# A change to a kernel

A Trainium2 kernel in raw Bass. Each change is traced through the code before it is run; then its result is given, and at the end why.

## The inputs

The reference program's inputs, by name, type and shape:

~~~text
x: float32 [8, 1024, 128]
adj: int32 [1024, 1024]
L0_gnn_Wq: float32 [128, 128]
L0_gnn_bq: float32 [128]
L0_gnn_Wk: float32 [128, 128]
L0_gnn_bk: float32 [128]
L0_gnn_Wv: float32 [128, 128]
L0_gnn_bv: float32 [128]
L0_gnn_Wo: float32 [128, 128]
L0_gnn_bo: float32 [128]
L0_gnn_gamma: float32 [128]
L0_gnn_beta: float32 [128]
L0_ffn_gate_w: float32 [128, 8]
L0_ffn_gate_b: float32 [8]
L0_ffn_W1: float32 [8, 128, 256]
L0_ffn_b1: float32 [8, 256]
L0_ffn_W2: float32 [8, 256, 128]
L0_ffn_b2: float32 [8, 128]
~~~

## The kernel

This version passes the check below. Parts that the changes do not touch are left out, as marked.

~~~python
from contextlib import ExitStack
import concourse.bass as bass
from concourse import mybir
ALU = mybir.AluOpType
ACT = mybir.ActivationFunctionType
AX = mybir.AxisListType
F32 = mybir.dt.float32
F16 = mybir.dt.float16
BF16 = mybir.dt.bfloat16
I32 = mybir.dt.int32
U32 = mybir.dt.uint32
P = 128
WSCALE = 256.0
QKSCALE = 64.0
EPS = 1e-5
LIMIT = 10.0
RSQRT_MAGIC = float(0x5F3759DF - 0x400000)
NEWTON = 3
STAT_STEPS = 7 + 3 * NEWTON
def gnn_moe(nc, x, adj, Wq, bq, Wk, bk, Wv, bv, Wo, bo, gamma, beta, gate_w, gate_b, W1, b1, W2, b2, out):
    NB, N, D = x.shape
    T = N // P
    HEADS, DH = 4, 32
    E, _, HID = W1.shape
    KH = HID // P
    HALF = N // 2
    TH = T // 2
    STEPS = 2 * T
    STACKS = 8
    GROUP = 8
    TAIL = 4
    RING = 12
    SPREADS = 8
    DEPTH = 2
    LAG = 13
    SHUFFLED = 2
    PAIRS = E * (E - 1) // 2
    CAP = NB * N
    DUMMY = PAIRS * CAP
    ROW = D + 5
    SHIFT, RSTD, SHARES, TOKEN = D, D + 1, D + 2, D + 4
    BLOCKS = (NB - 1) * N // P + PAIRS - 1
    SET = 2 * T
    DENSE = NB // 2
    GATED = (range(0, 2), range(2, 4), range(5, 7), range(7, 8))
    TURNED = (0, 1, 2, 3, 5, DENSE, 6, 7)
    SOONER = TURNED[0:2]
    SETS = len(GATED)
    AHEAD = 8
    ROWS = 12
    COPIES = 8
    TWOS = [range(i, min(i + 2, BLOCKS)) for i in range(0, BLOCKS, 2)]
    assert D == P and HEADS * DH == D and N == 1024 and HALF == 512 and KH == 2 and E == 8
    QSCALE = float(DH) ** -0.5
    SCORE = QKSCALE * QKSCALE
    ctx = ExitStack()
    with ctx:
        def sb(name, shape, dt):
            return ctx.enter_context(nc.sbuf_tensor(name, shape, dt))
        def sem(name):
            return ctx.enter_context(nc.semaphore(name))
# ... lines 62 to 68 left out
        earlier = sb("earlier", [P, P], BF16)
# ... lines 70 to 103 left out
        def prob_at(s, u):
            r = s % 4
            part = w_mem[2 * r + u][:, :] if r < 2 else prob_ring[:, (2 * (r - 2) + u) * 2 * HALF:(2 * (r - 2) + u + 1) * 2 * HALF]
            return part.rearrange("p (h n) -> p h n", h=2)
        def mask_at(t):
            return prob_ring[:, t * HALF:(t + 1) * HALF].bitcast(BF16).rearrange("p (k q) -> p k q", k=T)
# ... lines 110 to 137 left out
        TILES = NB * T
# ... lines 139 to 148 left out
        region, before, amount, offset, start, column, steps = [take(1) for _ in range(7)]
# ... lines 150 to 172 left out
        def w1_slot(u):
            return (qk_hi, qk_lo)[u % COPIES // 4][:, u % 4, :]
        blk_hi, blk_lo = [v[:, :, :].rearrange("p a n -> p (a n)").rearrange("p (r n) -> p r n", r=AHEAD)
                          for v in (xT_hi, xT_lo)]
        score_ps = ctx.enter_context(nc.psum_tensor("score_ps", [P, 4, HALF], F32))
        sum_ps = ctx.enter_context(nc.psum_tensor("sum_ps", [P, 2, HALF], F32))
        side_ps = ctx.enter_context(nc.psum_tensor("side_ps", [P, 2, HALF], F32))
        den_ps = side_ps[:, 1, 0:HALF // 2]
        qk_dram = nc.dram_tensor("qk_dram", (4, P, N), F16, kind="Internal").ap()
        rinv_dram = nc.dram_tensor("rinv_dram", (2, P, HALF // 2), F32, kind="Internal").ap()
        b2_dram = nc.dram_tensor("b2_dram", (2, E * E, 2 * P), F16, kind="Internal").ap()
        rows_dram = nc.dram_tensor("rows_dram", (DUMMY + P, ROW), F32, kind="Internal").ap()
        def side(i):
            return side_ps[:, i, :]
        def x2T_at(c):
            return x2T_mem[c % 4 // 2][:, c % 2, :]
        def turned_at(c):
            return score_ps[:, c if c < 4 else 0, :]
        def logits_at(g):
            return side(0) if g == 0 else score_ps[:, 2, HALF // 2:HALF] if g is None else score_ps[:, 2, :]
        def turn_no(b):
            return 2 * TURNED.index(b)
        def all_z(k):
            return score_ps[:, 1 + 2 * k, :]
        def all_y(u):
            return (sum_ps[:, 1, :], side(1))[u % 2].rearrange("p (t d) -> p t d", t=TH)
        def all_kept(u):
            return rspread[:, u % SPREADS, :].rearrange("p (t d) -> p t d", t=TH)
        def table_at(i):
            return score_ps[:, 2 * i, :]
        def side_tiles(i):
            return side_ps[:, i, :].rearrange("p (t d) -> p t d", t=TH)
# ... lines 205 to 207 left out
        adj_loaded = [sem(f"adj_loaded{t}") for t in range(T)]
        ffn_w_loaded = sem("ffn_w_loaded")
        w1_loaded = sem("w1_loaded")
        all_hi_ready = sem("all_hi_ready")
# ... lines 212 to 218 left out
        all_y_done = sem("all_y_done")
        all_y_kept = sem("all_y_kept")
        all_added = sem("all_added")
        all_stored = sem("all_stored")
# ... lines 223 to 302 left out
        blk_turned = sem("blk_turned")
# ... lines 304 to 312 left out
        LAST = NB - 1
        SIZES = [GROUP] * (LAST * STEPS // GROUP) + [TAIL] * (STEPS // TAIL)
        STARTS = [sum(SIZES[:G]) for G in range(len(SIZES) + 1)]
        def group_of(g):
            G = [STARTS[G] <= g < STARTS[G + 1] for G in range(len(SIZES))].index(True)
            return G, g - STARTS[G]
        SPREAD_BY = (7, 8, 8, 11, 13, 15, 17, 18, 19, 20, 21, 22, 23, 24, 25, 26)
        CHUNK_BY = (5, 6, 7, 8, 10, 11, 13, 14, 16, 18, 19, 20, 21, 22, 23, 24)
# ... lines 321 to 325 left out
        STORED = (LAST * STEPS) // GROUP + T // TAIL
        def loaded(g):
            return g < STEPS * LAST + T and group_of(g)[1] >= SHUFFLED
        def shuffles_by(g):
            return sum(not loaded(n) for n in range(g + 1))
        CONSTS = 5 + 2 + GROUP + TAIL + 1
        MORE_CONSTS = E + (E - 2) + 6
        GATE_OPS = 27
        TABLE_OPS = 29
        BATCHES = (range(0, 1), range(1, 2), range(2, NB - 4), range(NB - 4, NB))
        EARLY = 4
        def wait(eng, s, value):
            if not isinstance(value, int) or value > 0:
                eng.wait_ge(s, value)
        def batches(body):
            for b in range(NB):
                body(b)
        def stacks_of(i):
            return ((qstack, (0, 0, 1, 1)), (kstack, (0, 1, 0, 1)))[i]
        out_rows = out.rearrange("b n d -> (b n) d")
        def x1_tiles(b):
            return x1_rows(b)[:, :, 0:D]
        def x1_rows(first, end=None):
            end = first + 1 if end is None else end
            return x1[:, first:end, :].rearrange("p b (t c) -> p (b t) c", c=ROW)
        block = ctx.enter_context(nc.Block())
        @block.sync
        def _(sp):
            def load_x(i):
                first, end = BATCHES[i].start, BATCHES[i].stop
                sp.dma_start(x1_rows(first, end)[:, :, 0:D],
                             x[first:end].rearrange("b (t p) d -> p (b t) d", p=P)).then_inc(x_loaded[i], 16)
# ... lines 358 to 423 left out
            for k in range(KH):
                sp.dma_start(w2_k[k][:, :].rearrange("p (e d) -> p e d", e=E),
                             W2.rearrange("e (k p) d -> k p e d", p=P)[k]).then_inc(ffn_w_loaded, 16)
            sp.wait_ge(res_ready, 2 * LAST)
            sp.dma_start(b2_raw, b2).then_inc(ffn_w_loaded, 16)
            sp.wait_ge(b2_ready, 1)
            for e in range(2):
# ... lines 431 to 442 left out
            def load_places(c):
                last = min(4 * c + 4, BLOCKS)
                sp.load(places[c % 2][0:2 * (last - 4 * c)], row_table[0:1, 8 * c:2 * last])
# ... lines 446 to 450 left out
            def load_b2(i):
                pair_at = sp.snap(places[i // 4 % 2][2 * (i % 4) + 1], min_val=0, max_val=E * E - 1)
                sp.dma_start(b2_ring[0:2, i % AHEAD, :],
                             b2_dram[:, bass.ds(pair_at, 1), :].rearrange("i o d -> i (o d)")).then_inc(b2_loaded[i % AHEAD], 16)
# ... lines 455 to 626 left out
        def _(act):
# ... lines 628 to 648 left out
            def post_y(n, tiles):
                if tiles[0] == 0:
                    act.wait_ge(shift2_ready, n + 1)
                for t in tiles:
                    ins = act.activation(res[:, n % 2, t, :], res[:, n % 2, t, :], ACT.Identity,
                                         bias=shift2[:, n % 2, t:t + 1], scale=rstd2[:, n % 2, t:t + 1])
                if tiles[-1] == TH - 1:
                    ins.then_inc(y_ready, 1)
            def xT_high(bb, c, bank=0):
                act.wait_ge(xT_done, 2 * bb + c + 1)
                act.activation(xT_hi[:, c, :], side(bank), ACT.Copy).then_inc(xT_hi_ready, 1)
# ... lines 660 to 714 left out
                    if first and EARLY + 2 * s < T:
                        limit_copy(EARLY + 2 * s)
                        limit_copy(EARLY + 2 * s + 1)
                    if s > DEPTH:
                        ctx_copy(b, s - DEPTH - 1)
                    elif not first:
                        ctx_copy(b - 1, s - DEPTH - 1 + STEPS)
                    if not last:
                        if s - first in (1, 2):
                            xT_high(b + 1, s - first - 1)
                        if s - first in (3, 4, 5, 6):
                            qk_high(b + 1, s - first - 3)
                        if s in (10, 11):
                            v_copy(b + 1, 1 - par, s - 10)
                    exp(b, s, 1)
                    if not last:
                        if s - first in (6, 8):
                            store_parts(b + 1, (s - first - 6) // 2)
                    if s == 0 and not first and not last:
                        prep_xn(b + 1, range(TH, T))
                    if s in (1, 2) and first:
                        prep_xn(b + 1, range((s - 1) * TH, s * TH))
                    if s == STEPS - 1 and b + 2 < NB:
                        prep_xn(b + 2, range(TH))
                    if s == 3 and not first and not second:
                        post_y(2 * b - 3, range(TH))
                    if s in (12, 13) and not first and not last:
                        post_y(2 * b - 2, (range(0, 2), range(2, TH))[s - 12])
                    if s in (8, 9, 10, 11) and last:
                        n = s - 8
                        x2(SOONER[n // 2], range(n % 2 * TH, n % 2 * TH + TH))
            batches(body)
            def x2T_copy(c):
                act.wait_ge(x2T_done, c + 1)
                if c == 0:
                    act.wait_ge(parts_stored[0], 32 * NB)
                    act.wait_ge(parts_stored[1], 32 * NB)
                wait(act, gate_done, c - 3)
                half = c - turn_no(DENSE)
                if half in (0, 1):
                    act.activation(xT_hi[:, half, :], turned_at(c), ACT.Copy).then_inc(all_hi_ready, 1)
                if half in (4, 5):
                    act.wait_ge(all_lo_ready, half - 3)
                act.activation(x2T_at(c), turned_at(c), ACT.Copy).then_inc(x2T_ready, 1)
            def gate_exponent(g):
                act.wait_ge(gate_dve, GATE_OPS * g + 3)
                own = z[:, 0:T * len(GATED[g]), :]
                act.activation(own, own, ACT.Exp).then_inc(gate_exp, 1)
            def all_exponent():
                act.wait_ge(all_gate, 3)
                own = all_share[:, :, :]
                act.activation(own, own, ACT.Exp).then_inc(all_exp, 1)
            def w1_high(k):
                if k == 0:
                    act.wait_ge(w1_loaded, 16 * KH)
                    act.wait_ge(ctx_done, STEPS * NB - 1)
                    act.wait_ge(den_added, STEPS * NB - 1)
                act.activation(w1_split[:, :, 0, k, :], w1_raw[k][:, :].rearrange("p (e n) -> p e n", e=E), ACT.Copy,
                               scale=WSCALE).then_inc(w1_hi_ready, 1)
            def turned(b):
                x2T_copy(turn_no(b))
                x2T_copy(turn_no(b) + 1)
            def all_gelu(u):
                wait(act, all_y_done, u - 1)
                for k in range(KH):
                    act.wait_ge(all_z_done, KH * u + k + 1)
                    act.activation(all_hid[:, u % 2, k, :], all_z(k), ACT.Gelu, bias=vec[:, k, u % E:u % E + 1],
                                   scale=1.0 / WSCALE).then_inc(all_gelu_done, 1)
            def all_out(u):
                act.wait_ge(all_y_done, u + 1)
                if u == 0:
                    act.wait_ge(chunk_added, STEPS * NB)
                wait(act, all_added, TH * (u - SPREADS + 1))
                act.activation(all_kept(u), all_y(u), ACT.Copy).then_inc(all_y_kept, 1)
            ctx_copy(LAST, STEPS - 3)
            turned(0)
            post_y(2 * LAST - 2, range(TH))
            ctx_copy(LAST, STEPS - 2)
            turned(1)
            gate_exponent(0)
            ctx_copy(LAST, STEPS - 1)
            x2(2, range(T))
            turned(2)
            x2(3, range(T))
            post_y(2 * LAST - 1, range(TH))
            turned(3)
            w1_high(0)
            w1_high(1)
            gate_exponent(1)
            x2(5, range(T))
            turned(5)
            x2(DENSE, range(T))
            turned(DENSE)
            x2(6, range(T))
            all_gelu(0)
            turned(6)
            all_gelu(1)
            all_out(0)
            gate_exponent(2)
            all_exponent()
            post_y(2 * LAST, range(TH))
            post_y(2 * LAST + 1, range(TH))
            for u in range(2, 6):
                all_gelu(u)
                all_out(u - 1)
            for half in range(2):
                x2(7, range(half * TH, half * TH + TH))
                all_gelu(6 + half)
                all_out(5 + half)
            turned(7)
            all_gelu(8)
            all_out(7)
            gate_exponent(3)
            for u in range(9, 2 * E):
                all_gelu(u)
                all_out(u - 1)
            all_out(2 * E - 1)
            def blk_high(j):
                r, n = TWOS[j].start % AHEAD, len(TWOS[j])
                act.wait_ge(blk_turned, j + 1)
                wait(act, z_done, 2 * (TWOS[j].stop - AHEAD))
                act.activation(blk_hi[:, r:r + n, :], side_tiles(j % 2)[:, 0:n, :], ACT.Copy).then_inc(blk_hi_ready, 1)
            experts = [[act.alloc_register(f"expert_{j}_{n}") for n in range(8)] for j in range(2)]
            def load_experts(c):
                last = min(4 * c + 4, BLOCKS)
                act.load(experts[c % 2][0:2 * (last - 4 * c)], act_table[0:1, 8 * c:2 * last])
            def gelu(i, e):
                u = 2 * i + e
                no = act.snap(experts[i // 4 % 2][2 * (i % 4) + e], min_val=0, max_val=E - 1)
                act.wait_ge(z_done, u + 1)
                wait(act, y_done, 2 * (i - 4) + e + 1)
                for k in range(KH):
                    ins = act.activation(hid[:, i % 4, e, k, :], score_ps[:, u % 4, k * P:k * P + P], ACT.Gelu,
                                         bias=vec[:, k, bass.ds(no, 1)], scale=1.0 / WSCALE)
                ins.then_inc(gelu_done, 1)
            act.wait_ge(table_ready, 2)
            load_experts(0)
            for j in range(2):
                blk_high(j)
            for j in range(len(TWOS)):
                if j % 2 == 0 and TWOS[j].start + 4 < BLOCKS:
                    load_experts(j // 2 + 1)
                for i in TWOS[j]:
                    gelu(i, 0)
                    gelu(i, 1)
                if j + 2 < len(TWOS):
                    blk_high(j + 2)
        @block.vector
        def _(dve):
            def rsqrt(part, bb, n, st, mean, sq, var_, y, shift, step, done):
                at = STAT_STEPS * bb
                if part == 0:
                    dve.wait_ge(step, at + 1)
                    dve.tensor_tensor(mean[:, 0:n], st[:, 0:n, 1], st[:, 0:n, 4], ALU.add)
                    dve.tensor_tensor(var_[:, 0:n], st[:, 0:n, 2], st[:, 0:n, 5], ALU.add)
                    dve.tensor_tensor(sq[:, 0:n], st[:, 0:n, 1], st[:, 0:n, 4], ALU.subtract).then_inc(step, 1)
                    dve.wait_ge(step, at + 2)
                    dve.tensor_tensor(sq[:, 0:n], sq[:, 0:n], sq[:, 0:n], ALU.mult).then_inc(step, 1)
                    dve.tensor_scalar(mean[:, 0:n], mean[:, 0:n], -0.5, None, ALU.mult)
                if part == 1:
                    dve.wait_ge(step, at + 3)
                    dve.scalar_tensor_tensor(out=var_[:, 0:n], in0=sq[:, 0:n], scalar=D / 4.0, in1=var_[:, 0:n],
                                             op0=ALU.mult, op1=ALU.add).then_inc(step, 1)
                    dve.wait_ge(step, at + 4)
                    dve.tensor_scalar(var_[:, 0:n], var_[:, 0:n], 0.5 / D, 0.5 * EPS, ALU.mult, ALU.add).then_inc(step, 1)
                if part == 2:
                    dve.wait_ge(step, at + 5)
                    dve.tensor_scalar(y[:, 0:n].bitcast(I32), var_[:, 0:n].bitcast(I32), 1, None,
                                      ALU.logical_shift_right).then_inc(step, 1)
                    dve.wait_ge(step, at + 6)
                    dve.tensor_scalar(y[:, 0:n].bitcast(I32), y[:, 0:n].bitcast(I32), -1.0, RSQRT_MAGIC,
                                      ALU.mult, ALU.add).then_inc(step, 1)
                if part >= 3:
                    i = part - 3
                    dve.wait_ge(step, at + 7 + 3 * i)
                    dve.tensor_tensor(sq[:, 0:n], y[:, 0:n], y[:, 0:n], ALU.mult).then_inc(step, 1)
                    dve.wait_ge(step, at + 8 + 3 * i)
                    dve.scalar_tensor_tensor(out=sq[:, 0:n], in0=sq[:, 0:n], scalar=-1.0, in1=var_[:, 0:n],
                                             op0=ALU.mult, op1=ALU.mult).then_inc(step, 1)
                    dve.wait_ge(step, at + 9 + 3 * i)
                    dve.scalar_tensor_tensor(out=y[:, 0:n], in0=sq[:, 0:n], scalar=1.5, in1=y[:, 0:n],
                                             op0=ALU.add, op1=ALU.mult).then_inc(step, 1)
                    if i == NEWTON - 1:
                        dve.wait_ge(step, at + STAT_STEPS)
                        dve.tensor_tensor(shift[:, 0:n], mean[:, 0:n], y[:, 0:n], ALU.mult).then_inc(done, 1)
            def batches_at(i):
                return BATCHES[3].start if i == 3 else 0
            def prep_stats(i, batches):
                dve.wait_ge(x_loaded[i], 16)
                for bb in batches:
                    for t in range(T):
                        ins = dve.bn_stats(stats[:, (bb - batches_at(i)) * T + t, :], x1_tiles(bb)[:, t, :])
                    ins.then_inc(norm_step, 1)
            def prep_moments(i, batches):
                for bb in batches:
                    dve.wait_ge(norm_step, STAT_STEPS + bb)
                    for t in range(T):
                        ins = dve.bn_aggr(x1_rows(bb)[:, t, SHIFT:SHIFT + 2], stats[:, (bb - batches_at(i)) * T + t, :])
                if batches[-1] == BATCHES[i][-1]:
                    ins.then_inc(moments_ready, 1)
            def prep_rsqrt():
                for part in range(6):
                    rsqrt(part, 0, T, stats[:, 0:T, :], mean, msq, var_e, rstd, shift, norm_step, shift_ready)
            def xT_low(bb, c, bank=0):
                dve.wait_ge(xT_hi_ready, 2 * bb + c + 1)
                dve.tensor_tensor(xT_lo[:, c, :], side(bank), xT_hi[:, c, :], ALU.subtract).then_inc(xT_lo_ready, 1)
            def qk_low(bb, i, bank=0):
                dve.wait_ge(qk_hi_ready, 4 * bb + i + 1)
                dve.scalar_tensor_tensor(out=qk_lo[:, i, :], in0=side(bank), scalar=qk_bias[:, i // 2:i // 2 + 1],
                                         in1=qk_hi[:, i, :], op0=ALU.add, op1=ALU.subtract).then_inc(qk_lo_ready, 1)
            def copy_consts():
                dve.wait_ge(consts_made, MORE_CONSTS - 1)
                dve.tensor_copy(token_no[:], xn[:, 2, 0, 0:TILES].bitcast(I32)).then_inc(zeros_made, 1)
                dve.tensor_copy(pair_no[:], xn[:, 2, 1, 0:PAIRS].bitcast(I32)).then_inc(zeros_made, 1)
                dve.tensor_copy(lane[:], xn[:, 2, 2, 0:1].bitcast(I32)).then_inc(zeros_made, 1)
# ... lines 930 to 939 left out
            def invert(G):
                dve.wait_ge(den_added, STARTS[G + 1])
                wait(dve, rinv_stored, 16 * min(G, STORED))
                wait(dve, rspread_ready, shuffles_by(STARTS[G] - 1) if G else 0)
                dve.reciprocal(rinv[:], den_ps).then_inc(rinv_ready, 1)
            def spread(b, s):
                g = STEPS * b + s
                G, j = group_of(g)
                if j == 0:
                    dve.wait_ge(rinv_ready, G + 1)
                wait(dve, chunk_added, g - SPREADS + 1)
                for c in range(2):
                    ins = dve.stream_shuffle(rspread[:, s % SPREADS, c * (HALF // 2):(c + 1) * (HALF // 2)], rinv[:],
                                             [2 * j + c] * DH)
                ins.then_inc(rspread_ready, 1)
# ... lines 955 to 1010 left out
            def stats_of(b):
                gate_stats(b, 0)
                gate_stats(b, 1)
                gate_moments(b)
# ... lines 1015 to 1063 left out
            def per_tile(v, n):
                return v[:, 0:n].rearrange("p (t o) -> p t o", o=1).to_broadcast([P, n, E])
            def per_expert(v, n):
                return v[:, :].rearrange("p (o e) -> p o e", o=1).to_broadcast([P, n, E])
            def gate_logits(g):
                at, n = GATE_OPS * g, T * len(GATED[g])
                own, largest = z[:, 0:n, :], total[:, 0:n]
                dve.wait_ge(gate_done, turn_no(GATED[g][-1]) + 2)
                dve.tensor_tensor(own, logits_at(g)[:, 0:n * E].rearrange("p (t e) -> p t e", e=E),
                                  per_expert(gate_b_bc, n), ALU.add).then_inc(gate_dve, 1)
                dve.wait_ge(gate_dve, at + 1)
                dve.tensor_reduce(largest, own, AX.X, ALU.max).then_inc(gate_dve, 1)
                dve.wait_ge(gate_dve, at + 2)
                dve.tensor_tensor(own, own, per_tile(total, n), ALU.subtract).then_inc(gate_dve, 1)
# ... lines 1078 to 1087 left out
            def gate_choice(g):
                at, n = GATE_OPS * g, T * len(GATED[g])
                exps, probs, others = z[:, 0:n, :], prob[:, 0:n, :], rest[:, 0:n, :]
                first, second, lower, higher, kept, swapped, three, pairs = [
                    v[:, 0:n] for v in (rank1, rank2, low, high, keep, swap, tri, pair)]
                dve.wait_ge(gate_exp, g + 1)
                dve.tensor_reduce(total[:, 0:n], exps, AX.X, ALU.add).then_inc(gate_dve, 1)
                dve.wait_ge(gate_dve, at + 4)
                dve.reciprocal(total[:, 0:n], total[:, 0:n]).then_inc(gate_dve, 1)
                dve.wait_ge(gate_dve, at + 5)
                dve.tensor_tensor(probs, exps, per_tile(total, n), ALU.mult).then_inc(gate_dve, 1)
                dve.wait_ge(gate_dve, at + 6)
                top(gate_dve, at + 6, n, probs, best, rank1)
                dve.tensor_tensor(others, per_expert(rank, n), per_tile(rank1, n), ALU.is_equal).then_inc(gate_dve, 1)
                dve.wait_ge(gate_dve, at + 11)
                dve.scalar_tensor_tensor(out=others, in0=others, scalar=-2.0, in1=probs, op0=ALU.mult,
                                         op1=ALU.add).then_inc(gate_dve, 1)
                dve.wait_ge(gate_dve, at + 12)
                top(gate_dve, at + 12, n, others, next_best, rank2)
                dve.tensor_tensor(lower, first, second, ALU.max)
                dve.tensor_tensor(higher, first, second, ALU.min)
                dve.tensor_tensor(kept, first, second, ALU.is_gt).then_inc(gate_dve, 1)
                dve.wait_ge(gate_dve, at + 17)
                dve.scalar_tensor_tensor(out=three, in0=lower, scalar=-3.0, in1=lower, op0=ALU.add, op1=ALU.mult)
                dve.tensor_scalar(swapped, kept, -1.0, 1.0, ALU.mult, ALU.add).then_inc(gate_dve, 1)
                dve.wait_ge(gate_dve, at + 18)
                wait(dve, slot_ready, g)
                dve.scalar_tensor_tensor(out=pairs, in0=three, scalar=0.5, in1=higher, op0=ALU.mult,
                                         op1=ALU.add).then_inc(gate_dve, 1)
                dve.wait_ge(gate_dve, at + 19)
                if g == 0:
                    dve.wait_ge(zeros_made, 5)
                wait(dve, prefix_done, g)
                dve.tensor_tensor(chosen[:, SET - n:SET, :], pair_no[:, :].rearrange("p (o r) -> p o r", o=1).to_broadcast([P, n, PAIRS]),
                                  pairs.rearrange("p (t o) -> p t o", o=1).to_broadcast([P, n, PAIRS]),
                                  ALU.is_equal).then_inc(gate_dve, 1)
                for v, (value, which) in enumerate(((best, kept), (next_best, swapped), (best, swapped), (next_best, kept))):
                    ins = dve.scalar_tensor_tensor(out=share[v][:, 0:n], in0=value[:, 0:n], scalar=1.0, in1=which, op0=ALU.mult,
                                                   op1=ALU.mult)
                ins.then_inc(gate_dve, 1)
                dve.wait_ge(gate_dve, at + 21)
                rows = x1_rows(GATED[g].start, GATED[g].stop)
                for v in range(2):
                    ins = dve.tensor_tensor(rows[:, :, SHARES + v], share[2 * v][:, 0:n], share[2 * v + 1][:, 0:n], ALU.add)
                ins.then_inc(shares_ready, 1)
            def gate_slots(g):
                at, n = GATE_OPS * g + 21, T * len(GATED[g])
                before_this = sum_ps[:, 0, 0:(SET + 1) * PAIRS].rearrange("p (t r) -> p t r", r=PAIRS)
                places, rows, pairs = place[:, 0:n, :], at_row[:, 0:n], pair[:, 0:n]
                dve.wait_ge(prefix_done, g + 1)
                dve.tensor_tensor(places, before_this[:, SET - n:SET, :],
                                  count.rearrange("p (o r) -> p o r", o=1).to_broadcast([P, n, PAIRS]),
                                  ALU.add).then_inc(gate_dve, 1)
                dve.wait_ge(gate_dve, at + 1)
                dve.tensor_tensor(count, before_this[:, SET, :], count, ALU.add).then_inc(gate_dve, 1)
                dve.tensor_tensor(places, places, chosen[:, SET - n:SET, :], ALU.mult).then_inc(gate_dve, 1)
                dve.wait_ge(gate_dve, at + 3)
                dve.tensor_reduce(rows, places, AX.X, ALU.add).then_inc(gate_dve, 1)
                dve.wait_ge(gate_dve, at + 4)
                dve.scalar_tensor_tensor(out=rows, in0=pairs, scalar=float(CAP), in1=rows, op0=ALU.mult,
                                         op1=ALU.add).then_inc(gate_dve, 1)
                dve.wait_ge(gate_dve, at + 5)
                dve.tensor_copy(slot[:, T * GATED[g].start:T * GATED[g].stop], rows).then_inc(gate_dve, 1)
                dve.wait_ge(gate_dve, at + 6)
                dve.tensor_copy(rows, pairs).then_inc(slot_ready, 1)
# ... lines 1153 to 1183 left out
            def all_low(half):
                c = turn_no(DENSE) + half
                dve.wait_ge(x2T_ready, c + 1)
                dve.wait_ge(all_hi_ready, half + 1)
                dve.tensor_tensor(xT_lo[:, half, :], x2T_at(c), xT_hi[:, half, :], ALU.subtract).then_inc(all_lo_ready, 1)
            def all_combine(units):
                for u in units:
                    half, e = u // E, u % E
                    dve.wait_ge(all_y_kept, u + 1)
                    if u == 0:
                        dve.wait_ge(all_shares, 1)
                    for t in range(TH):
                        if e:
                            dve.wait_ge(all_added, TH * (u - 1) + t + 1)
                        row = x1_tiles(DENSE)[:, half * TH + t, :]
                        dve.scalar_tensor_tensor(out=row, in0=all_kept(u)[:, t, :], scalar=all_share[:, half * TH + t, e:e + 1],
                                                 in1=row, op0=ALU.mult, op1=ALU.add).then_inc(all_added, 1)
            def w1_low(k):
                dve.wait_ge(w1_hi_ready, k + 1)
                dve.scalar_tensor_tensor(out=w1_split[:, :, 1, k, :], in0=w1_raw[k][:, :].rearrange("p (e n) -> p e n", e=E),
                                         scalar=WSCALE, in1=w1_split[:, :, 0, k, :], op0=ALU.mult,
                                         op1=ALU.subtract).then_inc(w1_split_ready, 1)
            def b2_parts():
                dve.tensor_scalar(b2_split[:, 0, :], b2_raw, WSCALE, None, ALU.mult).then_inc(b2_step, 1)
                dve.wait_ge(b2_step, 1)
                dve.scalar_tensor_tensor(out=b2_split[:, 1, :], in0=b2_raw, scalar=WSCALE, in1=b2_split[:, 0, :], op0=ALU.mult,
                                         op1=ALU.subtract).then_inc(b2_ready, 1)
            def table():
                def step(k):
                    dve.wait_ge(table_step, k)
                def summed(v, n):
                    return v[:, 16 - n:16 - n + PAIRS]
# ... lines 1216 to 1271 left out
                dve.tensor_scalar(pair_row, rows[:, 0, :], float(E), None, ALU.mult).then_inc(table_step, 1)
                dve.tensor_scalar(row_table.rearrange("p (n e) -> p e n", e=2)[:, 0, :], rows[:, 2, :], 1.0, None, ALU.mult)
                step(25)
                dve.scalar_tensor_tensor(out=row_table.rearrange("p (n e) -> p e n", e=2)[:, 1, :], in0=rows[:, 1, :], scalar=1.0,
                                         in1=pair_row, op0=ALU.mult, op1=ALU.add)
                for e in range(2):
                    dve.tensor_scalar(pe_table.rearrange("p (n e) -> p e n", e=2)[:, e, :], rows[:, e, :], float(P), None, ALU.mult)
                for e in range(2):
                    ins = dve.tensor_scalar(act_table.rearrange("p (n e) -> p e n", e=2)[:, e, :], rows[:, e, :], 1.0, None,
                                            ALU.mult)
                ins.then_inc(table_ready, 2)
                dve.wait_ge(valid_spread, 1)
                dve.tensor_scalar(barred, table_at(1)[:, 2 * P:3 * P], lane[:, 0:1], None,
                                  ALU.is_le).then_inc(table_step, 1)
                step(26)
                dve.scalar_tensor_tensor(out=barred, in0=table_at(1)[:, P:2 * P], scalar=lane[:, 0:1], in1=barred, op0=ALU.is_gt,
                                         op1=ALU.add).then_inc(table_step, 1)
                step(27)
                dve.tensor_scalar(barred, barred, float(2 * CAP), None, ALU.mult).then_inc(table_ready, 1)
            def blk_norm(i):
                row = blk[:, i % ROWS, :]
                dve.wait_ge(blk_loaded[i % ROWS], 16 * (i // ROWS + 1))
                wait(dve, blk_turned, (i - AHEAD) // 2 + 1)
                dve.tensor_scalar(blk_x2[:, i % AHEAD, :], row[:, 0:D], row[:, RSTD:RSTD + 1], row[:, SHIFT:SHIFT + 1], ALU.mult,
                                  ALU.add).then_inc(blk_normed, 1)
            def blk_low(j):
                r, n = TWOS[j].start % AHEAD, len(TWOS[j])
                dve.wait_ge(blk_hi_ready, j + 1)
                wait(dve, z_done, 2 * (TWOS[j].stop - AHEAD))
                dve.tensor_tensor(blk_lo[:, r:r + n, :], side_tiles(j % 2)[:, 0:n, :], blk_hi[:, r:r + n, :],
                                  ALU.subtract).then_inc(blk_lo_ready, 1)
            experts = [[dve.alloc_register(f"expert_{j}_{n}") for n in range(8)] for j in range(2)]
            def load_experts(c):
                last = min(4 * c + 4, BLOCKS)
                dve.load(experts[c % 2][0:2 * (last - 4 * c)], pe_table[0:1, 8 * c:2 * last])
            def w1_copy(i, e):
                u = 2 * i + e
                at = dve.snap(experts[i // 4 % 2][2 * (i % 4) + e], min_val=0, max_val=(E - 1) * P)
                wait(dve, z_done, u - COPIES + 1)
                dve.tensor_copy(w1_slot(u), w1_parts[:, bass.ds(4 * at, 4 * P)]).then_inc(w1_copied, 1)
            def aim(j):
                first, end, n = TWOS[j].start, TWOS[j].stop, len(TWOS[j])
                for i in TWOS[j]:
                    dve.wait_ge(blk_loaded[i % ROWS], 16 * (i // ROWS + 1))
                    wait(dve, stored[i % AHEAD], 16 * (i // AHEAD))
                dve.scalar_tensor_tensor(out=target[:, first % AHEAD:first % AHEAD + n],
                                         in0=blk[:, first % ROWS:first % ROWS + n, TOKEN],
                                         scalar=float(CAP - 1), in1=barred[:, first:end], op0=ALU.min,
                                         op1=ALU.max).then_inc(target_ready, n)
            def combine(i):
                row = blk[:, i % ROWS, :]
                dve.wait_ge(y_done, 2 * i + 2)
                dve.scalar_tensor_tensor(out=stage[:, i % AHEAD, :], in0=sum_ps[:, i % 2, 0:P], scalar=row[:, SHARES:SHARES + 1],
                                         in1=row[:, 0:D], op0=ALU.mult, op1=ALU.add).then_inc(half_done, 1)
                dve.wait_ge(half_done, i + 1)
                dve.scalar_tensor_tensor(out=stage[:, i % AHEAD, :], in0=sum_ps[:, i % 2, P:2 * P],
                                         scalar=row[:, SHARES + 1:SHARES + 2], in1=stage[:, i % AHEAD, :], op0=ALU.mult,
                                         op1=ALU.add).then_inc(rows_ready, 1)
            def late_context(s):
                return ctx_sb[:, (STEPS * LAST + s) % RING, :]
            def late_products(steps):
                for s in steps:
                    dve.wait_ge(ctx_copied, STEPS * LAST + s + 1)
                    dve.wait_ge(rspread_ready, shuffles_by(STEPS * LAST + s))
                    dve.tensor_tensor(late_context(s), late_context(s), rspread[:, s % SPREADS, :], ALU.mult).then_inc(tail_step, 1)
            def late_sums():
                total = late_context(T)
                for k in range(1, T):
                    dve.wait_ge(tail_step, T + k - 1)
                    last = k == T - 1
                    if last:
                        dve.wait_ge(chunk_added, STEPS * LAST + T)
                        dve.wait_ge(wo_done, 2 * LAST)
                    ins = dve.tensor_tensor(ctxT[:, 1, :] if last else total, total, late_context(T + k), ALU.add)
                    ins.then_inc(chunk_added if last else tail_step, T if last else 1)
            def last_final(half):
                n = 2 * LAST + half
                dve.wait_ge(x_beta_ready, NB)
                dve.wait_ge(y_ready, n + 1)
                dve.wait_ge(x1_ready, n + 1)
                dve.tensor_tensor(res[:, half, :, :], res[:, half, :, :], rows_bc[:, 1:2, :].to_broadcast([P, TH, P]),
                                  ALU.mult).then_inc(y_scaled, 1)
                dve.wait_ge(y_scaled, n + 1)
                x1_half = x1_tiles(LAST)[:, half * TH:half * TH + TH, :]
                dve.tensor_tensor(x1_half, res[:, half, :, :], x1_half, ALU.add).then_inc(x1_ready, 1)
            spread(LAST, STEPS - TAIL - 2)
            spread(LAST, STEPS - TAIL - 1)
            dve.wait_ge(exp_done, 2 * STEPS * NB)
            dve.wait_ge(rows_begun, 16 * (PAIRS + 1))
            dve.memset(chosen[:, SET, :], 0.0).then_inc(zeros_made, 1)
            dve.memset(count, 0.0).then_inc(zeros_made, 1)
            for v in (needs, ends_a, ends_b):
                dve.memset(v[:, 0:16], 0.0)
            dve.tensor_copy(x1_rows(0, NB)[:, :, TOKEN], token_no[:])
            stats_of(5)
            gate_logits(0)
            gate_choice(0)
            late_products(range(T, T + TAIL))
            gate_slots(0)
            stats_of(6)
            gate_logits(1)
            gate_choice(1)
            invert(len(SIZES) - 1)
            w1_low(0)
            w1_low(1)
            gate_slots(1)
            all_low(0)
            all_low(1)
            dve.wait_ge(ffn_w_loaded, 16 * (KH + 1))
            b2_parts()
            for j in range(TAIL):
                spread(LAST, STEPS - TAIL + j)
            late_products(range(T + TAIL, STEPS))
            late_sums()
            post_res(LAST, 0)
            post_stats(2 * LAST)
            post_moments(2 * LAST)
            post_res(LAST, 1)
            post_stats(2 * LAST + 1)
            post_moments(2 * LAST + 1)
            gate_logits(2)
            all_logits()
            gate_choice(2)
            last_final(0)
            last_final(1)
            gate_slots(2)
            stats_of(7)
            all_choice()
            all_combine(range(0, 4))
            gate_logits(3)
            gate_choice(3)
            all_combine(range(4, 6))
            gate_slots(3)
            dve.wait_ge(wo_done, 2 * NB)
            dve.memset(ctxT[:, :, :], 0.0).then_inc(b2_cleared, 1)
            table()
            dve.wait_ge(table_ready, 3)
            dve.wait_ge(w1_split_ready, KH)
            all_combine(range(6, 2 * E))
            load_experts(0)
            for i in range(4):
                w1_copy(i, 0)
                w1_copy(i, 1)
            for j in range(3):
                for i in TWOS[j]:
                    blk_norm(i)
            for j in range(2):
                blk_low(j)
            for j in range(len(TWOS)):
                if j + 3 < len(TWOS):
                    for i in TWOS[j + 3]:
                        blk_norm(i)
                if j + 2 < len(TWOS):
                    if j % 2 == 0:
                        load_experts(j // 2 + 1)
                    for i in TWOS[j + 2]:
                        w1_copy(i, 0)
                        w1_copy(i, 1)
                    blk_low(j + 2)
                aim(j)
                for i in TWOS[j]:
                    combine(i)
        @block.tensor
        def _(pe):
            def turn(dst, src, idn):
                return pe.transpose(dst, src, idn)
            def three(dst, a_hi, a_lo, b_hi, b_lo):
                pe.matmul(dst, a_hi, b_hi, start=True, stop=False)
                pe.matmul(dst, a_hi, b_lo, start=False, stop=False)
                return pe.matmul(dst, a_lo, b_hi, start=False, stop=True)
            pe.wait_ge(consts_ready, 5 + 2)
            pe.wait_ge(w_loaded, 16 * 8)
            for i in range(4):
                ins = turn(side_tiles(0)[:, i, :], wqkvo_raw[:, i, :], ident[:])
            ins.then_inc(w_turned, 1)
            pe.matmul(side(1)[:, 0:E * KH + 3], vec_raw, ident[0:E * KH + 3, 0:E * KH + 3],
                      start=True, stop=True).then_inc(w_turned, 1)
            def xT(bb, c, bank=0):
                pe.wait_ge(xn_ready, 2 * bb + c + 1)
                for t in range(TH):
                    ins = turn(side_tiles(bank)[:, t, :], xn[:, bb % 3, c * TH + t, :], ident[:])
                ins.then_inc(xT_done, 1)
            def qk_proj(bb, i, bank=0):
                c = i % 2
                pe.wait_ge(xT_lo_ready, 2 * bb + c + 1)
                three(side(bank), wqkv_hi[:, i // 2, :], wqkv_lo[:, i // 2, :], xT_hi[:, c, :],
                      xT_lo[:, c, :]).then_inc(qk_proj_done, 1)
            def v_proj(bb, c, bank=0):
                for t in range(TH):
                    ins = three(side_tiles(bank)[:, t, :], xT_hi[:, c, t * P:t * P + P], xT_lo[:, c, t * P:t * P + P],
                                wqkv_hi[:, 2, :], wqkv_lo[:, 2, :])
                ins.then_inc(v_proj_done, 1)
            def scores(b, par, s, u):
                k, half = s % T, s // T
                if b == 0 and s == 0 and u == 0:
                    pe.wait_ge(stacked_half, 16 * STACKS)
                if (s == T // 2 if b == 0 else s == 0) and u == 0:
                    pe.wait_ge(stacked, 16 * STACKS * (b + 1))
                wait(pe, clip_done, 2 * STEPS * b + 2 * s + u - 1)
                for h in (2 * u, 2 * u + 1):
                    ins = pe.matmul(score_ps[:, h, :], kstack[:, par, h, k * P:k * P + P],
                                    qstack[:, par, h, half * HALF:half * HALF + HALF], start=True, stop=True)
                ins.then_inc(qk_done, 1)
            def contexts(b, par, s):
                k, g = s % T, STEPS * b + s
                if s == 0:
                    pe.wait_ge(v_ready, 2 * b + 2)
                pe.wait_ge(exp_done, 2 * g + 2)
                wait(pe, ctx_copied, g - 1)
                for h in range(HEADS):
                    head = slice(DH * h, DH * h + DH)
                    ins = pe.matmul(sum_ps[head, s % 2, :], v_sb[:, par, k, head], prob_at(s, h // 2)[:, h % 2, :],
                                    start=True, stop=True, tile_position=(0, DH * h))
                ins.then_inc(ctx_done, 1)
            def denominators(b, s):
                G, j = group_of(STEPS * b + s)
                columns = gather if SIZES[G] == GROUP else gather_last
                if b == 0 and s == 0:
                    pe.wait_ge(consts_ready, CONSTS)
                if j == 0:
                    wait(pe, rinv_ready, G)
                pe.wait_ge(exp_done, 2 * (STEPS * b + s) + 2)
                for c in range(2):
                    for h in range(HEADS):
                        ins = pe.matmul(den_ps[DH * h:DH * h + DH, :], columns[:, j, 1 - c:DH + 1 - c],
                                        prob_at(s, h // 2)[:, h % 2, c * (HALF // 2):(c + 1) * (HALF // 2)],
                                        start=(j == 0 and c == 0), stop=(j == SIZES[G] - 1 and c == 1),
                                        tile_position=(0, DH * h))
                ins.then_inc(den_added, 1)
            def wo(n):
                pe.matmul(side_tiles(0), ones_row[:], bo_parts[:, :].rearrange("p (o d) -> p o d", o=1).to_broadcast([P, TH, P]),
                          start=True, stop=False)
                pe.wait_ge(chunk_added, T * (n + 1))
                for t in range(TH):
                    ins = pe.matmul(side_tiles(0)[:, t, :], ctxT[:, n % 2, t * P:t * P + P], woT[:], start=False,
                                    stop=(t == TH - 1))
                ins.then_inc(wo_done, 1)
            pe.wait_ge(w_split, 5)
            pe.wait_ge(w_low, 1)
            for c in range(2):
                xT(0, c, c)
            for i in range(4):
                if i >= 2:
                    pe.wait_ge(qk_lo_ready, i - 1)
                qk_proj(0, i, i % 2)
            for c in range(2):
                pe.wait_ge(qk_lo_ready, 3 + c)
                v_proj(0, c, c)
# ... lines 1520 to 1636 left out
            def turn_table():
# ... lines 1638 to 1644 left out
                ins.then_inc(valid_spread, 1)
            def turn_two(j):
                pe.wait_ge(blk_normed, TWOS[j].stop)
                wait(pe, blk_lo_ready, j - 1)
                for t, i in enumerate(TWOS[j]):
                    ins = turn(side_tiles(j % 2)[:, t, :], blk_x2[:, i % AHEAD, :], ident[:])
                ins.then_inc(blk_turned, 1)
            experts = [[pe.alloc_register(f"expert_{j}_{n}") for n in range(8)] for j in range(2)]
            def load_experts(c):
                last = min(4 * c + 4, BLOCKS)
                pe.load(experts[c % 2][0:2 * (last - 4 * c)], pe_table[0:1, 8 * c:2 * last])
            def hidden(i, e):
                u = 2 * i + e
                if e == 0 and i % 2 == 0:
                    pe.wait_ge(blk_lo_ready, i // 2 + 1)
                pe.wait_ge(w1_copied, u + 1)
                wait(pe, gelu_done, u - 3)
                for k in range(KH):
                    hi, lo = [w1_slot(u)[:, (KH * part + k) * P:(KH * part + k + 1) * P] for part in range(2)]
                    ins = three(score_ps[:, u % 4, k * P:k * P + P], hi, lo, blk_hi[:, i % AHEAD, :], blk_lo[:, i % AHEAD, :])
                ins.then_inc(z_done, 1)
            def weights_at(i, e):
                return pe.snap(experts[i // 4 % 2][2 * (i % 4) + e], min_val=0, max_val=(E - 1) * P)
            def second(i, at, next_at):
                def out_of(e):
                    return sum_ps[:, i % 2, e * P:e * P + P]
                def w2_at(k, at):
                    return w2_k[k][:, bass.ds(at, P)]
                wait(pe, rows_ready, i - 1)
                pe.wait_ge(b2_loaded[i % AHEAD], 16 * (i // AHEAD + 1))
                pe.matmul(sum_ps[:, i % 2, 0:2 * P], unscale[:], b2_ring[:, i % AHEAD, :], start=True, stop=False)
                pe.wait_ge(gelu_done, 2 * i + 1)
                pe.matmul(out_of(0), hid[:, i % 4, 0, 0, :], w2_at(0, at), start=False, stop=False)
                at_1 = weights_at(i, 1)
                pe.matmul(out_of(0), hid[:, i % 4, 0, 1, :], w2_at(1, at), start=False, stop=False).then_inc(y_done, 1)
                pe.wait_ge(gelu_done, 2 * i + 2)
                pe.matmul(out_of(1), hid[:, i % 4, 1, 0, :], w2_at(0, at_1), start=False, stop=False)
                following = next_at()
                pe.matmul(out_of(1), hid[:, i % 4, 1, 1, :], w2_at(1, at_1), start=False, stop=True).then_inc(y_done, 1)
                return following
            def gates(b):
                for half in range(2):
                    turn_x2(turn_no(b) + half)
                for half in range(2):
                    gate(turn_no(b) + half)
            def all_hidden(units):
                for u in units:
                    half, e = u // E, u % E
                    if u == 0:
                        pe.wait_ge(w1_split_ready, KH)
                    if e == 0:
                        pe.wait_ge(all_lo_ready, half + 1)
                    for k in range(KH):
                        wait(pe, all_gelu_done, KH * (u - 1) + k + 1)
                        three(all_z(k), w1_split[:, e, 0, k, :], w1_split[:, e, 1, k, :], xT_hi[:, half, :],
                              xT_lo[:, half, :]).then_inc(all_z_done, 1)
            def all_second(units):
                for u in units:
                    e = u % E
                    if u == 0:
                        pe.wait_ge(rinv_ready, len(SIZES))
                        pe.wait_ge(ctx_copied, STEPS * NB)
                        pe.wait_ge(all_b2_loaded, 16)
                        pe.wait_ge(ffn_w_loaded, 16 * (KH + 1))
                    wait(pe, all_y_kept, u - 1)
                    pe.matmul(all_y(u), unscale[0:2, :], all_b2[:, e, :, :].to_broadcast([2, TH, P]), start=True, stop=False)
                    for k in range(KH):
                        pe.wait_ge(all_gelu_done, KH * u + k + 1)
                        for t in range(TH):
                            ins = pe.matmul(all_y(u)[:, t, :], all_hid[:, u % 2, k, t * P:t * P + P], w2_k[k][:, e * P:e * P + P],
                                            start=False, stop=(k == KH - 1 and t == TH - 1))
                    ins.then_inc(all_y_done, 1)
            def all_experts(first, end):
                for u in range(first, end):
                    if u + 1 < 2 * E:
                        all_hidden([u + 1])
                    all_second([u])
            pe.wait_ge(clip_done, 2 * STEPS * NB)
            turn_x2(0)
            turn_x2(1)
            contexts(LAST, LAST % 2, STEPS - 2)
            denominators(LAST, STEPS - 2)
            turn_x2(2)
            turn_x2(3)
            pe.wait_ge(res_ready, 2 * LAST)
            for c in range(4):
                gate(c)
            contexts(LAST, LAST % 2, STEPS - 1)
            denominators(LAST, STEPS - 1)
            gates(2)
            pe.wait_ge(ctx_copied, STEPS * NB)
            prefix(0)
            gates(3)
            pe.wait_ge(gate_dve, 1)
            wo(2 * LAST)
            gates(5)
            prefix(1)
            gates(DENSE)
            all_hidden([0])
            all_experts(0, 1)
            gates(6)
            pe.wait_ge(res_ready, 2 * LAST + 1)
            wo(2 * LAST + 1)
            all_experts(1, 3)
            prefix(2)
            all_experts(3, 7)
            gates(7)
            all_experts(7, 10)
            prefix(3)
            all_experts(10, 12)
            turn_table()
            all_experts(12, 2 * E)
            pe.wait_ge(table_ready, 3)
            pe.wait_ge(b2_ready, 1)
            load_experts(0)
            at = weights_at(0, 0)
            for j in range(2):
                turn_two(j)
            for i in TWOS[0]:
                hidden(i, 0)
                hidden(i, 1)
            for i in range(BLOCKS):
                j = i // 2
                if i % 2 == 0 and j + 2 < len(TWOS):
                    turn_two(j + 2)
                if i % 2 == 0 and j + 1 < len(TWOS):
                    for n in TWOS[j + 1]:
                        hidden(n, 0)
                        hidden(n, 1)
                def next_at():
                    if i + 1 == BLOCKS:
                        return None
                    if (i + 1) % 4 == 0:
                        load_experts((i + 1) // 4)
                    return weights_at(i + 1, 0)
                at = second(i, at, next_at)
_INS = ["x", "adj", "L0_gnn_Wq", "L0_gnn_bq", "L0_gnn_Wk", "L0_gnn_bk", "L0_gnn_Wv", "L0_gnn_bv", "L0_gnn_Wo",
        "L0_gnn_bo", "L0_gnn_gamma", "L0_gnn_beta", "L0_ffn_gate_w", "L0_ffn_gate_b", "L0_ffn_W1", "L0_ffn_b1",
        "L0_ffn_W2", "L0_ffn_b2"]
def kernel(**inputs):
    import numpy as np
    import concourse.bacc as bacc
    from concourse.bass_utils import run_bass_kernel_spmd
    nc = bacc.Bacc("TRN2", target_bir_lowering=False, num_devices=1)
    arrays, args = {}, []
    for name in _INS:
        a = np.ascontiguousarray(inputs[name])
        arrays[f"in_{name}"] = a
        args.append(nc.dram_tensor(f"in_{name}", a.shape, mybir.dt.from_np(a.dtype), kind="ExternalInput").ap())
    out = nc.dram_tensor("out_x", inputs["x"].shape, F32, kind="ExternalOutput").ap()
    gnn_moe(nc, *args, out)
    r = run_bass_kernel_spmd(nc, [arrays], core_ids=[0])
    return r.results[0]["out_x"]
~~~

## The check

Each version is built for the chip and then run in the instruction-level simulator with its race detector on. The run must end, and the outputs must be finite and agree with the reference within bounds. A version can fail by a data race, a semaphore race, a deadlock, NaN or inf, wrong values, a read of memory that it has not written, or a refusal by the build. The simulator fills memory that was never written with NaN and refuses most reads of bytes that still belong to an earlier tile. The race detector takes semaphore waits and drains, with what follows from them, as order. Queue order serves between TensorE's matmuls and transposes, except in the row-tile case below; on another engine it does not order a compute instruction's write after an earlier compute instruction's read, whatever the distance. It also counts as data races, when nothing orders them, two engines on one PSUM bank and 32-partition quadrant, reads included; two matmuls from different row tiles of one tiling mode into one bank and quadrant; and two Pool instructions in which different Q7 cores both read or both write the same 16 partitions, the cores being counted from each operand's start partition. A wait on an engine's compute instruction covers its earlier compute instructions. Most reads of SBUF or PSUM bytes last written under another tensor's name are refused, padding included.

## Change 1, to the kernel above

~~~diff
--- before.py
+++ after.py
@@ -812,9 +812,13 @@
             all_out(0)
             gate_exponent(2)
             all_exponent()
+            all_gelu(2)
             post_y(2 * LAST, range(TH))
+            all_gelu(3)
             post_y(2 * LAST + 1, range(TH))
-            for u in range(2, 6):
+            all_out(1)
+            all_out(2)
+            for u in range(4, 6):
                 all_gelu(u)
                 all_out(u - 1)
             for half in range(2):
@@ -822,9 +826,9 @@
                 all_gelu(6 + half)
                 all_out(5 + half)
             turned(7)
+            gate_exponent(3)
             all_gelu(8)
             all_out(7)
-            gate_exponent(3)
             for u in range(9, 2 * E):
                 all_gelu(u)
                 all_out(u - 1)
@@ -1369,6 +1373,8 @@
             late_products(range(T, T + TAIL))
             gate_slots(0)
             stats_of(6)
+            dve.wait_ge(ffn_w_loaded, 16 * (KH + 1))
+            b2_parts()
             gate_logits(1)
             gate_choice(1)
             invert(len(SIZES) - 1)
@@ -1377,8 +1383,6 @@
             gate_slots(1)
             all_low(0)
             all_low(1)
-            dve.wait_ge(ffn_w_loaded, 16 * (KH + 1))
-            b2_parts()
             for j in range(TAIL):
                 spread(LAST, STEPS - TAIL + j)
             late_products(range(T + TAIL, STEPS))
@@ -1407,16 +1411,20 @@
             table()
             dve.wait_ge(table_ready, 3)
             dve.wait_ge(w1_split_ready, KH)
-            all_combine(range(6, 2 * E))
+            all_combine(range(6, 2 * E - 2))
             load_experts(0)
+            for j in range(2):
+                for i in TWOS[j]:
+                    blk_norm(i)
             for i in range(4):
                 w1_copy(i, 0)
                 w1_copy(i, 1)
-            for j in range(3):
-                for i in TWOS[j]:
-                    blk_norm(i)
-            for j in range(2):
-                blk_low(j)
+            all_combine(range(2 * E - 2, 2 * E - 1))
+            blk_low(0)
+            all_combine(range(2 * E - 1, 2 * E))
+            for i in TWOS[2]:
+                blk_norm(i)
+            blk_low(1)
             for j in range(len(TWOS)):
                 if j + 3 < len(TWOS):
                     for i in TWOS[j + 3]:
@@ -1758,8 +1766,9 @@
             pe.wait_ge(b2_ready, 1)
             load_experts(0)
             at = weights_at(0, 0)
-            for j in range(2):
-                turn_two(j)
+            turn_two(0)
+            pe.wait_ge(all_y_kept, 2 * E)
+            turn_two(1)
             for i in TWOS[0]:
                 hidden(i, 0)
                 hidden(i, 1)
~~~

### Trace

1. The diff, in order.
 - ACT, tail: `all_gelu(2)` moves before `post_y(2 * LAST)` and `all_gelu(3)` before `post_y(2 * LAST + 1)`; then `all_out(1)`, `all_out(2)`, and the loop starts at 4. Touches `all_hid`, `all_z` (score banks 1, 3), `all_y` (sum bank 1, side bank 1), `rspread`, `all_gelu_done`, `all_y_kept`.
 - ACT: `gate_exponent(3)` moves ahead of `all_gelu(8)` and `all_out(7)`; touches `z`, `gate_exp`.
 - DVE: the `ffn_w_loaded` wait and `b2_parts()` move from after `all_low(1)` to after `stats_of(6)`; touches `b2_raw`, `b2_split`, `b2_step`, `b2_ready`.
 - DVE: `all_combine` is cut into units 6..13, 14 and 15; four `blk_norm`, eight `w1_copy` and `blk_low(0)` now come between the pieces.
 - PE: `pe.wait_ge(all_y_kept, 2 * E)` is put between `turn_two(0)` and `turn_two(1)`.

2. ACT units 2 to 5: is every unit still issued once and in order? Gelus run 0,1,2,3, then 4,5 in the loop, then 6,7. Outs run 0,1,2, then 3,4, then 5,6. Each unit appears once, so the counts of `all_gelu_done` and `all_y_kept` keep their meaning.

3. Does a cycle arise there? `all_gelu(2)` waits `all_y_done` >= 1 and `all_z_done` >= 5, 6. PE runs `all_hidden([2])` at the head of `all_experts(1, 3)`, after `wo(2 * LAST + 1)`. That `wo` needs `chunk_added` from `late_sums`, and its predecessor needs `res_ready` from `post_res(LAST, 0)`. DVE issues both before `gate_logits(2)`, and ACT already waits on that in `gate_exponent(2)`. `hidden(2)` needs `all_gelu_done` >= 4, from gelu(1).
 `all_gelu(3)` needs `all_y_done` >= 2: `all_second([1])` waits `all_y_kept` >= 0 and `all_gelu_done` >= 4, both available. `all_out(2)` needs `all_y_done` >= 3: second(2) needs `all_y_kept` >= 1, given by out(0), and gelu(2). second(3) needs `all_y_kept` >= 2, given by out(1). `prefix(2)` lies after second(2), so no out hangs on it. The two `post_y` calls wait only on `shift2_ready`, and the printed DVE side (`post_moments`) does not wait for ACT's later units; `last_final` waits `y_ready` afterwards. The chain advances.

4. Buffers of these units. gelu(3) rewrites `all_hid` slot 1 last read by second(1); `all_y_done` >= 2 covers it. gelu(4) rewrites slot 0 and waits 3. second(3) rewrites side bank 1 only after out(1). hidden(3) rewrites bank 1 after `all_gelu_done` >= 5, and bank 3 after 6. The moved `post_y` works on `res`, `shift2` and `rstd2`, named by neither. Every reuse keeps its own semaphore.

5. `gate_exponent(3)` waits `gate_dve` >= 84. DVE reaches `gate_logits(3)` after `all_combine(range(0, 4))`, which needs `all_y_kept` >= 4; ACT has issued outs 0..6 by then. `gate_logits(3)` also needs `gate_done` >= 16, from PE's `gates(7)`, fed by `turned(7)` issued earlier. `gate_slots(2)` needs `prefix(2)`, which precedes `all_experts(3, 7)`. PE does not need gelu(8) or out(7) before `gates(7)`: second(6) asks `all_y_kept` >= 5 and gelu(6). So ACT proceeds. What did the old position imply? It put out(7) before `gate_exp` = 4; the consumer of out(7), `all_combine`, has its own `all_y_kept` wait, and `gate_choice(3)` touches only gate buffers and `x1` share columns. Nothing printed loses an order.

6. `b2_parts` early: can its wait be met? SP loads `w2_k`, waits `res_ready` >= 14, then loads `b2_raw`. `res_ready` 14 belongs to earlier batches' rows, and PE's `gate(0)` already depends on it, hence `gate_logits(0)` too. Any earlier SP waits are in the omitted lines 358 to 423. The jobs moved behind the wait are `gate_logits(1)`, `invert(17)`, `w1_low` and `all_low`. Does a rinv store need `invert(17)`? `STORED` is 14 + 2 = 16, so stores cover groups 0..15 only, and G = 17 is stored by none.

7. Does `b2_split` lose an ordering it needed? Its address is in an omitted line. Formerly `invert(17)` stood before it, which waits all `den_added`, meaning every read of the probabilities is over. At the new place, `gate_slots(0)` has waited `prefix_done` >= 1, and PE issues `prefix(0)` after `contexts(LAST, ..., STEPS - 1)` and `denominators(LAST, STEPS - 1)`; matmuls complete in program order, so those reads are covered as well. Within `b2_parts` the second op waits `b2_step` 1. SP's `b2_ready` wait and PE's are merely met sooner.

8. DVE hunk, early `blk_norm(0..3)`. They wait `blk_loaded`; their `blk_turned` waits are zero or negative. Whether SP or Pool load rows only after `all_added` is full is in omitted lines; not decidable here, and no printed wait does so. `blk_normed` still rises 1..6 in order. The placement of `blk_x2` is omitted too.
 `w1_copy` for u = 0..7 writes the eight slots of `qk_hi` and `qk_lo`; no printed reader of these in the all-expert phase, which reads `xT_hi`, `xT_lo` and `w1_split`. `w1_parts` was complete from `w1_low`, issued far before, with `w1_split_ready` waited.

9. Old order gave PE's `turn_two` a hidden cover: `blk_normed` came after all combines, hence after `all_y_kept` = 16. Now it does not. `turn_two(0)` writes side bank 0. The remaining outputs use sum bank 1 (u = 14) and side bank 1 (u = 15), so bank 0 is free; its last reader is `post_res` of `wo`, before `gate_logits(2)` on DVE, and PE has since waited `table_ready` 3. `turn_two(1)` writes side bank 1, which ACT reads in out(15). Question: PSUM collision? The new `pe.wait_ge(all_y_kept, 2 * E)` stands between, and closes it. `hidden(0, 0)` onward writes score banks 0..3 after the same wait, and gelu(15) precedes out(15) on ACT; a wait on an engine's compute instruction covers its earlier compute instructions. `second(0)` writes sum bank 0, and `second(1)` bank 1 whose out(14) is covered.

10. Are `xT_hi` and `xT_lo` overwritten under PE's reads of units 8..15? `blk_high(0)` is issued after `all_out(15)`, which waited `all_y_done` >= 16, so hidden(15) has finished. `blk_low(0)` waits `blk_hi_ready` >= 1 and inherits that. It reads side bank 0 after ACT has finished there, while ACT's `blk_high(1)` and PE's `turn_two(1)` are on bank 1. `turn_two(2)` waits `blk_lo_ready` >= 1 before rewriting bank 0.

11. Deadlock in the tail? DVE before `blk_low(0)`: units 6..13 need `all_y_kept` up to 14, unit 14 needs 15. out(15) needs `all_added` >= 4 * 8 = 32, given by units 0..7. PE's wait for 16 therefore ends. `blk_low(0)` needs `blk_turned` 1, from `turn_two(0)` with `blk_normed` >= 2, already given. Unit 15 follows; its per-tile waits want 60..63, set by unit 14 (and `e` = 7, so they are taken). `blk_norm(4, 5)` reach 6 for `turn_two(2)`. `blk_low(1)` needs `blk_turned` 2, from `turn_two(1)` past the new wait. The middle loop is unaltered: at j = 0 it norms TWOS[3], loads experts 1, and copies u = 8..11 behind `z_done` >= 1..4. All can be met.

12. Weighing. The riskiest new access is `turn_two(1)` into side bank 1 against ACT's read in `all_out(15)`; `pe.wait_ge(all_y_kept, 2 * E)` closes it. Left open are unseen placements of `b2_split` and `blk_x2`, and unseen SP or Pool waits ahead of row loads, the last of which would give a hang. The printed lines show no fault, so the forecast is that the version passes.

Verdict before the run: it passes the check (chance of passing: 77 in 100).

### Result

The version passed the check.

## Why change 1 passed

A near version failed with a data race:

~~~text
PsumBankConflict: PSUM bank conflict (core 0): Activation READ(side_ps) and the earlier PE WRITE(side_ps) both use PSUM bank 7, partitions 0-31, and nothing orders them: the earlier instruction is PE instruction #2989 and engine Activation is only synchronized with PE instructions through #2985.
Prior Instruction I-16311 :  PE Matmult out=[dt.float32@side_ps_set+640:[[1024, 128], [1, 128]]] in=[dt.float32@ident_set:[[128, 128], [1, 128]], dt.float32@ctx_sb_set+1980:[[6144, 128], [1, 128]]] start_tensor_calc=True stop_tensor_calc=True is_transpose=True tile_size=(128, 128) tile_position=(0, 0)  update:S[blk_turned]++1
[cut]
~~~

From that version to this one:

~~~diff
--- before.py
+++ after.py
@@ -1767,6 +1767,7 @@
             load_experts(0)
             at = weights_at(0, 0)
-            for j in range(2):
-                turn_two(j)
+            turn_two(0)
+            pe.wait_ge(all_y_kept, 2 * E)
+            turn_two(1)
             for i in TWOS[0]:
                 hidden(i, 0)
~~~

The weak place is PSUM bank 7, `side_ps[:, 1, :]`. `all_y(15)` is `side(1)`, which ACT reads in `all_out(15)`, and `turn_two(1)` writes the same bank through `side_tiles(1)`. In the kernel before the change, `turn_two` waited `blk_normed`. DVE issued every `blk_norm` after `all_combine(range(6, 2 * E))`, whose last unit waits `all_y_kept` 16, so the read was over. The change moves the first four `blk_norm` ahead of units 14 and 15, so `blk_normed` 4 no longer implies that. `pe.wait_ge(all_y_kept, 2 * E)` restores the order.

The near version lacks only that wait. Its message names a PE transpose at `side_ps_set+640` that updates `blk_turned`: 640 is 512 + 128, the second tile of `turn_two(1)`. The later ACT read is likely `all_out(15)`; the message prints no ACT instruction id. PE #2985 and #2989 lie four apart, which fits four transposes after the last `all_second` matmul.

`turn_two(0)` may stay ahead of the wait because it uses bank 6.

The rule is that nothing may leave two engines unordered on one bank and quadrant. It comes from the message, and the Trainium skill's PSUM page states the same hardware error.

The trace in hindsight. The forecast was right, and step 9 decided it: it asked about side bank 1 and closed the question with the added wait. Step 11 is false where it says "its per-tile waits want 60..63": `TH * (u - 1) + t + 1` at u = 15 gives 57..60, which are the values unit 14 sets, so the conclusion stands. Step 6 is false in "The jobs moved behind the wait are", since its list lacks `gate_choice(1)` and `gate_slots(1)`. Step 3 is too wide in "so no out hangs on it": that holds for outs 1 and 2, but `second(3)`, which `all_out(3)` waits for, follows `prefix(2)` on PE. Step 3 also calls `post_moments` printed, though its body is left out. Steps 3 and 6 to 9 rested partly on left-out lines: `post_moments`, SP's waits, where `b2_split` and `blk_x2` lie, the row loads, `prefix` and `post_res`. The pass settles those doubts for the simulator only.

To carry over. When work that raises a semaphore is moved ahead of other work on its engine, check each waiter of that semaphore for PSUM banks whose last reader was covered only by the old order, and look for a direct wait on that reader.
